# A change to a kernel

A Trainium2 kernel in raw Bass. Each change is traced through the code before it is run; then its result is given, and at the end why.

## The inputs

From the reference program:

~~~python
kernel_name = 'mk_decoder_preln_d2_seqx_r4_f9c74f'
~~~

The reference program's inputs, by name, type and shape:

~~~text
x: float32 [8, 112, 512]
ctx_2048: float32 [8, 375, 512]
pos_BxS2: int32 [8, 375]
itok_BxS_4096_4607: int32 [8, 112]
L0_attn_Wq: float32 [512, 512]
L0_attn_Wk: float32 [512, 512]
L0_attn_Wv: float32 [512, 512]
L0_attn_Wo: float32 [512, 512]
L0_xattn_wq: float32 [512, 512]
L0_xattn_bq: float32 [512]
L0_xattn_wkv: float32 [1024, 512]
L0_xattn_bkv: float32 [1024]
L0_xattn_wp: float32 [512, 512]
L0_xattn_bp: float32 [512]
L0_ffn_ln_w: float32 [512]
L0_ffn_ff_ln_w: float32 [512]
L0_ffn_wq: float32 [512, 2048]
L0_ffn_wk: float32 [512, 512]
L0_ffn_wv: float32 [512, 512]
L0_ffn_wo: float32 [2048, 512]
L0_ffn_wg: float32 [512, 16]
L0_ffn_w1: float32 [16, 512, 512]
L0_ffn_w3: float32 [16, 512, 512]
L0_ffn_w2: float32 [16, 512, 512]
L1_attn_Wq: float32 [512, 512]
L1_attn_bq: float32 [512]
L1_attn_Bq: float32 [16, 512]
L1_attn_Aq: float32 [512, 16]
L1_attn_Wk: float32 [512, 512]
L1_attn_bk: float32 [512]
L1_attn_Bk: float32 [16, 512]
L1_attn_Ak: float32 [512, 16]
L1_attn_Wv: float32 [512, 512]
L1_attn_bv: float32 [512]
L1_attn_Bv: float32 [16, 512]
L1_attn_Av: float32 [512, 16]
L1_attn_Wo: float32 [512, 512]
L1_attn_bo: float32 [512]
L1_attn_Bo: float32 [16, 512]
L1_attn_Ao: float32 [512, 16]
L1_xattn_Wq: float32 [2048, 512]
L1_xattn_Wk: float32 [512, 512]
L1_xattn_Wv: float32 [512, 512]
L1_xattn_Wo: float32 [512, 2048]
L1_xattn_q_norm_w: float32 [128]
L1_xattn_k_norm_w: float32 [128]
L1_ffn_gate_w: float32 [16, 512]
L1_ffn_w1: float32 [16, 704, 512]
L1_ffn_w2: float32 [16, 512, 352]
L1_ffn_shared_w1: float32 [1408, 512]
L1_ffn_shared_w2: float32 [512, 704]
~~~

## The kernel

This version passes the check below. Parts that the changes do not touch are left out, as marked.

~~~python
from contextlib import ExitStack
import numpy as np
import concourse.bass as bass
from concourse import mybir
F32 = mybir.dt.float32
F32R = mybir.dt.float32r
I32 = mybir.dt.int32
U32 = mybir.dt.uint32
BF16 = mybir.dt.bfloat16
ALU = mybir.AluOpType
ACT = mybir.ActivationFunctionType
AX = mybir.AxisListType
B = 8
T = 112
# ... lines 15 to 18 left out
HB = B // 2
# ... lines 20 to 27 left out
    def __init__(self, nc, ins, out, ctx):
        self.nc, self.ins, self.out = nc, ins, out
        self.scratch, self.together = {}, None
        self.x = ctx.enter_context(nc.sbuf_tensor("x_tok", [T, B, D], F32))
        self.hT_hi = ctx.enter_context(nc.sbuf_tensor("hT_hi", [128, KC, NT], F32R))
        self.hT_lo = ctx.enter_context(nc.sbuf_tensor("hT_lo", [128, KC, NT], F32R))
        self.ident = ctx.enter_context(nc.sbuf_tensor("ident", [128, 128], F32))
# ... lines 35 to 39 left out
    def __init__(self, core, name):
        self.core, self.nc, self.name, self.ctx, self.own_sems = core, core.nc, name, ExitStack(), []
        self.shared = core.together
# ... lines 43 to 56 left out
    def sb(self, name, shape, dt=F32):
        return self.ctx.enter_context(self.nc.sbuf_tensor(f"{self.name}_{name}", shape, dt))
    def psum(self, banks=8):
# ... lines 60 to 62 left out
    def sem(self, name):
        self.own_sems.append(self.nc.alloc_semaphore(f"{self.name}_{name}"))
        return self.own_sems[-1]
# ... lines 66 to 69 left out
class Together(Stage):
    def __enter__(self):
        self.ctx.__enter__()
        self.ps, self.used = self.sb_psum(), 0
        self.block = self.ctx.enter_context(self.nc.Block())
        self.core.together = self
        return self
    def __exit__(self, *a):
        self.core.together = None
        super().__exit__(*a)
    def sb_psum(self):
        return self.ctx.enter_context(self.nc.psum_tensor(f"{self.name}_psum", [128, 8, 512], F32))
# ... lines 82 to 86 left out
    def __init__(self, eng, sem):
        self.eng, self.sem, self.base, self.n = eng, sem, 0, 0
# ... lines 89 to 95 left out
        self.base, self.n = turn * per_turn + start, 0
def norm_stage(core, name, layer_norm=True, h0=None, rms_eps=None, rms_w=None, quantise=False, rows_to=None):
    with Stage(core, name) as s:
        x, ident = core.x, core.ident
# ... lines 100 to 115 left out
        ps = s.psum(2)
        rows_out = s.sem("rows_out")
        w_in, expo_set, var_ready, rstd_ready = s.sem("w_in"), s.sem("expo_set"), s.sem("var_ready"), s.sem("rstd_ready")
        h_ready, t_done, raw_ready, hi_ready, lo_ready = (s.sem(n) for n in ("h_ready", "t_done", "raw_ready", "hi_ready", "lo_ready"))
# ... lines 120 to 140 left out
            def pair(j):
                for u in range(2):
                    b = 2 * j + u
                    pool.wait_ge(hi_ready, b + 1)
                    pool.tensor_tensor(core.hT_lo[:, :, bass.ds(b * T, T)], raw[:, u, :, :],
                                       core.hT_hi[:, :, bass.ds(b * T, T)].bitcast(F32), ALU.subtract).then_inc(lo_ready, 1)
# ... lines 147 to 227 left out
            def pair(j):
                for u in range(2):
                    b = 2 * j + u
                    slot = b if rows_to is not None else u
                    pe.wait_ge(h_ready, b + 1)
                    reuse(pe, raw_ready, 2 * j)
                    for c in range(KC):
                        last = pe.transpose(ps[:, u, c * T:(c + 1) * T], h_slice(slot, c), ident[0:T, 0:T])
                    last.then_inc(t_done, 1)
# ... lines 237 to 243 left out
            def pair(j):
                for u in range(2):
                    b = 2 * j + u
                    act.wait_ge(raw_ready, b + 1)
                    act.activation(core.hT_hi[:, :, bass.ds(b * T, T)], raw[:, u, :, :], ACT.Copy).then_inc(hi_ready, 1)
# ... lines 249 to 284 left out
def reuse(eng, sem, value):
    if not isinstance(value, int) or value > 0:
        eng.wait_ge(sem, value)
def table_stage(core, name, pos, rows, cols, tables):
    half = 64
# ... lines 290 to 345 left out
    def __init__(self, s, rows, half, eps):
        self.rows, self.half, self.heads, self.eps = rows, half, 256 // half, eps
        self.straight = s.sb("straight", [rows, 2, 512])
        self.crossed = s.sb("crossed", [rows, 2, 512])
        self.z = s.sb("z", [rows, 2, 512])
        self.x_read, self.z_ready, self.z_used = s.sem("x_read"), s.sem("z_ready"), s.sem("z_used")
        if eps is not None:
            self.square = s.sb("square", [rows, 2, 512])
            self.ss = s.sb("ss", [rows, 2, self.heads])
            self.ms = s.sb("ms", [rows, 2, self.heads])
            self.rstd = s.sb("rstd", [rows, 2, self.heads])
            self.expo = s.sb("expo", [rows, self.heads])
            self.expo_set, self.square_done, self.ss_done = s.sem("expo_set"), s.sem("square_done"), s.sem("ss_done")
            self.ms_ready, self.rstd_done = s.sem("ms_ready"), s.sem("rstd_done")
        self.added = s.sem("rope_added")
# ... lines 361 to 406 left out
def context_stage(core, name, wk, wv, k_to, v_to, biases=None, tables=None, eps=None):
# ... lines 408 to 426 left out
        ps = s.psum()
# ... lines 428 to 581 left out
def route_stage(core, name, w_route, top_k, renormalise, routing, h_rows, acc, acc_from_x):
    with Stage(core, name) as s:
        E, W = N_ROUTED, routing.n_items
# ... lines 585 to 596 left out
        before = s.sb("before", [128, 128])
# ... lines 598 to 602 left out
        first = s.sb("first", [1, E])
# ... lines 604 to 609 left out
        ps = s.psum()
        ROUTE, PLACE, TOTAL = 0, 1, 2
        g_in, x_out, pads_out, comb_out = (s.sem(n) for n in ("g_in", "x_out", "pads_out", "comb_out"))
        g_hi_ready, g_lo_ready, routed, ex_ready, ex_done, made, dve_order, chosen, placed, comb_ready = (
            s.sem(n) for n in ("g_hi_ready", "g_lo_ready", "routed", "ex_ready", "ex_done", "made", "dve_order",
                               "chosen", "placed", "comb_ready"))
# ... lines 616 to 743 left out
def shared_and_route_stage(core, name, w_up, w_down, experts, chunks, to, w_route, top_k, routing, h_rows):
    with Stage(core, name) as s:
# ... lines 746 to 748 left out
        offs = [sum(chunks[:c]) for c in range(n_c)]
# ... lines 750 to 762 left out
        E, W = N_ROUTED, routing.n_items
# ... lines 764 to 775 left out
        before = s.sb("before", [128, 128])
# ... lines 777 to 781 left out
        first = s.sb("first", [1, E])
# ... lines 783 to 788 left out
        ps = s.psum()
# ... lines 790 to 796 left out
        g_hi_ready, g_lo_ready, routed, ex_ready, ex_done, made, dve_order, chosen, placed, comb_ready = (
            s.sem(n) for n in ("g_hi_ready", "g_lo_ready", "routed", "ex_ready", "ex_done", "made", "dve_order",
                               "chosen", "placed", "comb_ready"))
        block = s.block()
        n_zero = 11
        items = 2 * n_c
# ... lines 803 to 1077 left out
    def __init__(self, core, ctx, name, top_k):
        nc = core.nc
        self.n_items = (TT * top_k + N_ROUTED - 1 + 1) // 4 * 4 + 2
        assert self.n_items >= TT * top_k + N_ROUTED - 1
        self.pos = ctx.enter_context(nc.sbuf_tensor(f"{name}_pos", [128, TT, N_ROUTED], F32))
        self.ticks = ctx.enter_context(nc.sbuf_tensor(f"{name}_ticks", [1, self.n_items + 6], I32))
        self.place_no = ctx.enter_context(nc.sbuf_tensor(f"{name}_place_no", [128, (TT + 1) * 128], F32))
class Tick:
    def __init__(self, eng, routing, j):
        word = eng.value_load(routing.ticks[0:1, bass.ds(j + 3, 1)], min_val=0, max_val=2 ** 23 - 1)
        self.e, self.which, self.due = word % 16, (word // 16) % 8, (word // 128) % 2
        self.e_before, self.which_before, self.due_before = (word // 256) % 16, (word // 4096) % 8, (word // 32768) % 2
        self.e_next, self.which_next = (word // 65536) % 16, (word // 2 ** 20) % 8
def routed_expert_stage(core, name, routing, w_up, w_down, chunks, h_rows, acc, x_after):
    with Stage(core, name) as s:
        E, W = N_ROUTED, routing.n_items
        n_c, hid = len(chunks), sum(chunks)
        full = sum(c == 128 for c in chunks)
        offs = [sum(chunks[:c]) for c in range(n_c)]
# ... lines 1097 to 1102 left out
        rows = s.sb("rows", [128, 4, D + E])
# ... lines 1104 to 1118 left out
        ps = s.psum()
# ... lines 1120 to 1122 left out
        made, dve_order, onehot_ready, listed, idx_ready, h_transposed, h_hi_ready, h_ready = (
            s.sem(n) for n in ("made", "dve_order", "onehot_ready", "listed", "idx_ready", "h_transposed", "h_hi_ready", "h_ready"))
        gather_held, add_held, all_added = s.sem("gather_held"), s.sem("add_held"), s.sem("all_added")
        gathered, added = s.sems("gathered", 2), s.sems("added", 2)
        gu_done, gate_ready, act_ready, back_ready, a_transposed, a_hi_ready, a_ready, y_done, y_ready, x_in = (
            s.sem(n) for n in ("gu_done", "gate_ready", "act_ready", "back_ready", "a_transposed", "a_hi_ready", "a_ready",
                               "y_done", "y_ready", "x_in"))
# ... lines 1130 to 1142 left out
        def run(eng, tick):
            def peeled(ticks):
                for j in ticks:
                    tick(j, j % 4, lambda d: j + d if 0 <= j + d < W else None, Tick(eng, routing, j))
            peeled(range(-3, 8))
            with eng.Fori(2, (W + 2) // 4) as q:
                for j, u in ((4 * q, 0), (4 * q + 2, 2)):
                    now = Tick(eng, routing, j)
                    with eng.If(now.which_before != TT):
                        tick(j, u, lambda d: j + d, now)
                        tick(j + 1, u + 1, lambda d: j + 1 + d, Tick(eng, routing, j + 1))
# ... lines 1154 to 1385 left out
        self.ps = self.ctx.enter_context(self.nc.psum_tensor(f"{self.name}_psum", [128, 8, 512], F32))
        self.parts = {}
        return self
    def part(self, name, **programs):
        self.parts[name] = programs
# ... lines 1391 to 1398 left out
    def run(self, order):
        block = self.ctx.enter_context(self.nc.Block())
        @block.sync
        def _(sp):
            self.play(sp, "sync", order)
        @block.gpsimd
        def _(pool):
            self.play(pool, "gpsimd", order)
        @block.vector
        def _(dve):
            self.play(dve, "vector", order)
        @block.scalar
        def _(act):
            self.play(act, "scalar", order)
        @block.tensor
        def _(pe):
            self.play(pe, "tensor", order)
class RopeQkvPart:
    def __init__(self, g, name, half, eps, wq, wk, wv, q_to, k_to, v_to, q_tables, k_tables, tables_from=None):
        core, ps = g.core, g.ps
        n_blocks, n_rot, n_items = 6, 5 * TT, 6 * TT
# ... lines 1420 to 1439 left out
        self.steps = n_items + LR + 1
        weights = [core.ins[wq][n] for n in range(4)] + [core.ins[wk], core.ins[wv]]
# ... lines 1442 to 1547 left out
        def gpsimd(pool):
# ... lines 1549 to 1551 left out
            for step in range(self.steps):
# ... lines 1553 to 1566 left out
                        pool.tensor_tensor(zh, zh, rstd[:, r, :].unsqueeze(2).to_broadcast([128, heads, 2 * half]), ALU.mult).then_inc(z_ready, 1)
# ... lines 1568 to 1574 stand in the diff
        self.w_hi = w_hi = g.sb(f"{name}_w_hi", [128, 3, KC, D], F32R)
        self.w_lo = w_lo = g.sb(f"{name}_w_lo", [128, 3, KC, D], F32R)
        b_col = g.sb(f"{name}_b_col", [128, 2, KC]) if biases else None
# ... lines 1578 to 1592 left out
        order = [("weight", 0), ("weight", 1)] + [("group", i) for i in range(4)] + [("weight", 2)]
# ... lines 1594 to 1596 left out
        self.steps, self.first_half = len(order), 15
# ... lines 1598 to 1646 left out
        def gpsimd(pool):
            for kind, n in order:
                if kind == "weight" and n > 0:
                    for c in range(KC):
                        pool.wait_ge(hi_ready, KC * n + c + 1)
                        pool.tensor_tensor(w_lo[:, n % 3, c, :], w_raw[:, n % 2, c, :], w_hi[:, n % 3, c, :].bitcast(F32),
                                           ALU.subtract).then_inc(w_ready[n], 1)
                yield
# ... lines 1655 to 1689 left out
        def tensor(pe):
            seen = set()
            for kind, i in order:
                if kind == "weight":
                    n = i
                    if lora:
# ... lines 1696 to 1698 left out
                        for c in range(KC):
                            bank = lora_banks[c] if n < 3 else banks[c % n_b]
# ... lines 1701 to 1704 left out
                            pe.matmul(ps[:, bank, :], lora_b[:, n % 2, c * 128:(c + 1) * 128], lora_a[:, n % 2, :],
                                      start=True, stop=True).then_inc(lora_done, 1)
# ... lines 1707 to 1712 stand in the diff
                    if n not in seen:
                        pe.wait_ge(w_ready[n], k + 1)
                    if n < 2:
                        tok, cols = slice(half * HALF, (half + 1) * HALF), slice(j * 128, (j + 1) * 128)
# ... lines 1717 to 1728 left out
        g.part(name, sync=sync, scalar=scalar, gpsimd=gpsimd, vector=vector, tensor=tensor)
# ... lines 1730 to 1732 left out
class SelfAttentionPart:
    def __init__(self, g, name, dh, made_by, q_at, k_at, v_at, heads, scale, s_banks, t_banks, o_banks, mask=None, mask_op=None):
        core, ps = g.core, g.ps
        group, W = 4, 2
        n_items = heads // group
        n_steps = n_items // W
# ... lines 1739 to 1745 stand in the diff
        v = g.sb(f"{name}_v", [T, 2, n_kv * (dh + 1) + 128])
        p = g.sb(f"{name}_p", [T, RING, group, T])
        pt = g.sb(f"{name}_pt", [T, W, group, T])
        mask_sb = g.sb(f"{name}_mask", [T, T]) if mask else None
        mx = g.sb(f"{name}_mx", [T, RING, group])
        rinv = g.sb(f"{name}_rinv", [T, 2, group])
        O_RING, per_group = 4, 512 // (group * dh)
        self.o = o = g.sb(f"{name}_o", [T, O_RING, 512])
        self.evacs_per_group, self.o_ring = per_group, O_RING
        qk_in, v_in = g.sems(f"{name}_qk_in", 2), g.sems(f"{name}_v_in", 2)
        ones_set, mask_in = g.sem(f"{name}_ones_set"), g.sem(f"{name}_mask_in")
        s_done, mask_done, mx_ready, less_ready, exp_done, t_done, pt_ready, pv_done, rinv_ready, o_evac = (
            g.sem(f"{name}_{n}") for n in ("s_done", "mask_done", "mx_ready", "less_ready", "exp_done", "t_done", "pt_ready",
                                           "pv_done", "rinv_ready", "o_evac"))
        self.o_evac, self.o_used = o_evac, None
        n_all = B * n_steps
        N_S, N_T, N_O = len(s_banks), len(t_banks), len(o_banks)
# ... lines 1763 to 1767 left out
        def kv_of(n, j):
            return 4 * j + n if dh == 32 else n
        def pair(step, lag=0):
            at = step - lag
            return [(W * at + u, W * at + u - at // n_steps * n_items) for u in range(W)] if 0 <= at < n_all else []
# ... lines 1773 to 1800 left out
        def gpsimd(pool):
            pool.memset(v[:, :, :], 1.0).then_inc(ones_set, 1)
            yield
            yield
            for step in range(n_all + LE):
                for i, n in pair(step) if mask else []:
                    pool.wait_ge(mx_ready, i + 1)
                    pool.tensor_tensor(p[:, i % RING, :, :], p[:, i % RING, :, :], mx[:, i % RING, :].unsqueeze(2).to_broadcast([T, group, T]),
                                       ALU.subtract).then_inc(less_ready, 1)
                yield
        def tensor(pe):
# ... lines 1812 to 1817 stand in the diff
                    if step % n_steps == 0:
                        pe.wait_ge(qk_in[b % 2], (b // 2 + 1) * 32)
                    reuse(pe, mask_done if mask else less_ready, both[-1][0] - N_S + 1)
                    for j in range(group):
                        for i, n in both:
                            rows, (c_q, c_k) = rows_of(n), chunks_of(n, j)
                            last = pe.matmul(ps[0:T, s_banks[i % N_S], j * T:(j + 1) * T], q[rows, b % 2, c_q, :],
                                             k[rows, b % 2, c_k, :], start=True, stop=True)
# ... lines 1826 to 1837 stand in the diff
                    pe.wait_ge(pt_ready, i + 1)
                    reuse(pe, o_evac, i - N_O + 1)
                    for j in range(group):
                        first = kv_of(n, j) * (dh + 1)
                        last = pe.matmul(ps[0:T, o_banks[i % N_O], j * 128:(j + 1) * 128], pt[:, i % W, j, :],
                                         v[:, b % 2, first:first + 128], start=True, stop=True)
                    last.then_inc(pv_done, 1)
                yield
        def vector(dve):
            if mask:
                dve.wait_ge(mask_in, 16)
# ... lines 1849 to 1854 stand in the diff
                    out = ps[0:T, o_banks[i % N_O], :].rearrange("p (g e) -> p g e", e=128)
                    dve.reciprocal(rinv[:, i % 2, :], out[:, :, dh]).then_inc(rinv_ready, 1)
                    dve.wait_ge(rinv_ready, i + 1)
                    if part == 0:
                        reuse(dve, self.o_used, unit - O_RING + 1)
                    if dh == 32:
                        to = o[:, unit % O_RING, :].rearrange("p (c r d) -> p c r d", r=4, d=dh)[:, :, n, :]
                    else:
# ... lines 1863 to 1882 stand in the diff
            yield
            for step in range(n_all + LE):
                for i, n in pair(step, LT):
                    act.wait_ge(t_done, i + 1)
                    reuse(act, pv_done, i - W + 1)
                    src = ps[0:T, t_banks[i % N_T], 0:group * T].rearrange("p (i t) -> p i t", i=group)
                    act.copy(pt[:, i % W, :, :], src).then_inc(pt_ready, 1)
                for i, n in pair(step):
                    act.wait_ge(less_ready, i + 1)
                    act.activation(p[:, i % RING, :, :], p[:, i % RING, :, :], ACT.Exp, scale=scale).then_inc(exp_done, 1)
                yield
        g.part(name, sync=sync, gpsimd=gpsimd, tensor=tensor, vector=vector, scalar=scalar)
class CrossAttentionPart:
    def __init__(self, g, name, dh, q_at, k_at, v_at, key_chunks, scale, s_banks, t_banks, o_banks, W):
        core, ps = g.core, g.ps
        n_items = 16
        S, nch = sum(key_chunks), len(key_chunks)
        row_groups = 128 // dh
# ... lines 1901 to 1919 stand in the diff
        mx = g.sb(f"{name}_mx", [T, RING, 1])
        rsum = g.sb(f"{name}_rsum", [T, 2, n_items])
# ... lines 1922 to 1927 stand in the diff
        self.o_evac, self.o_used = o_evac, None
# ... lines 1929 to 1932 left out
        def items(step, lag=0):
            at = step - lag
            return [W * at + u for u in range(W)] if 0 <= at < n_all else []
        def sync(sp):
            yield
            def load_qk(b):
# ... lines 1939 to 1941 left out
                for cols, src in k_at(b):
                    sp.dma_start(k[:, u, :, cols], src.rearrange("(c p) t -> p c t", p=128)).then_inc(qk_in[u], 16)
# ... lines 1944 to 1950 stand in the diff
                             q_at(0)[c * n_q * 128:(c + 1) * n_q * 128].rearrange("(c p) t -> p c t", p=128)).then_inc(first_in[c], 16)
                for cols, src in k_at(0):
                    sp.dma_start(k[:, 0, c, cols], src[c * 128:(c + 1) * 128]).then_inc(first_in[c], 16)
# ... lines 1954 to 1956 left out
            for step in range(n_all + LE):
                b, n = step // n_steps + 1, step % n_steps
                if b < B and n == (1 if b == 1 else 0):
                    load_qk(b)
# ... lines 1961 to 1970 stand in the diff
                        pe.wait_ge(first_in[h // 4], 16 * (1 + n_k))
                    elif h == 0:
                        pe.wait_ge(qk_in[b % 2], ((b - 1) // 2 + 1) * 16 * (1 + n_k))
# ... lines 1974 to 2017 stand in the diff
                    reuse(dve, exp_done, i - RING + 1)
# ... lines 2019 to 2024 stand in the diff
            yield
            for step in range(n_all + LE):
                for t in items(step, LT):
                    act.wait_ge(t_done, t + 1)
# ... lines 2029 to 2034 left out
                    last.then_inc(pt_ready, 1)
                for i in items(step):
                    b, h, r = i // n_items, i % n_items, i % RING
# ... lines 2038 to 2048 stand in the diff
# ... lines 2049 to 2052 left out
        hi_ready, self.ready = g.sem(f"{name}_hi_ready"), g.sem(f"{name}_ready")
# ... lines 2054 to 2072 left out
        g.part(name, sync=sync, scalar=scalar, vector=vector)
class OutNormPart:
    def __init__(self, g, name, attention, n_k, w_hi, w_lo, weights_ready, banks, free=None, bias=None, quantise_in=False, norm="ln",
                 h0=None, rms_w=None, rms_eps=1e-5, rows_to=None, h=None):
        core, ps, x = g.core, g.ps, g.core.x
        o, n_o = attention.o, attention.o_ring
# ... lines 2079 to 2098 left out
        vec_in, bias_added, expo_set, oq_ready, t_done, hi_ready, lo_ready, mm_done, h0_added, added, h_ready, ht_done, ht_hi_ready, ht_ready = (
            g.sem(f"{name}_{n}") for n in ("vec_in", "bias_added", "expo_set", "oq_ready", "t_done", "hi_ready", "lo_ready", "mm_done",
                                           "h0_added", "added", "h_ready", "ht_done", "ht_hi_ready", "ht_ready"))
        dve_order, var_ready, rstd_ready = (g.sem(f"{name}_{n}") for n in ("dve_order", "var_ready", "rstd_ready"))
        rows_out = g.sems(f"{name}_rows_out", 2)
        self.ht_ready, attention.o_used = ht_ready, (oq_ready if quantise_in else t_done)
# ... lines 2105 to 2110 left out
        self.steps = 1 + (B - 1) * stride + LOW + 1
# ... lines 2112 to 2132 left out
        def gpsimd(pool):
            pool.memset(expo[:, :], -0.5).then_inc(expo_set, 1)
            def phase(b, at):
                if at == ADD or at == NORM and two_norms:
                    j = n_pow * b + int(at == NORM)
                    if j == 0:
                        pool.wait_ge(expo_set, 1)
                    pool.wait_ge(var_ready, j + 1)
                    pool.tensor_tensor(rstd[:, j % 2, :], var_eps[:, j % 2, :], expo[:, :], ALU.pow).then_inc(rstd_ready, 1)
            yield from each(pool, phase)
# ... lines 2143 to 2292 left out
        g.part(name, sync=sync, gpsimd=gpsimd, scalar=scalar, vector=vector, tensor=tensor)
class ReadyGemmPart:
    def __init__(self, g, name, w, scale, bias, ht_ready, to, banks, stage):
        core, ps = g.core, g.ps
# ... lines 2297 to 2299 left out
        self.steps = 8
# ... lines 2301 to 2319 left out
        def vector(dve):
            for i in range(8):
# ... lines 2322 to 2326 left out
                dve.tensor_scalar(stage[:, i % 4, :], ps[:, banks[i % len(banks)], 0:HALF], scale[:, m:m + 1], b_col[:, m:m + 1],
# ... lines 2328 to 2335 stand in the diff
        order.append("a")
        done_a += 1
        while done_p < left_p and done_p * 6 < left_p * done_a:
# ... lines 2339 to 2345 stand in the diff
    for _ in range(then // 2):
        order += ["o"] * (2 if done_o + 2 <= n_o else 0) + ["then"]
        done_o += 2
    order += ["o"] * (n_o - min(done_o, n_o)) + ["then"] * (then - then // 2)
    return order
class ContextPart:
    def __init__(self, g, name, wk, wv, k_to, v_to, biases, k_banks, v_banks):
        core, ps = g.core, g.ps
# ... lines 2354 to 2370 left out
        self.steps = 1 + B * KC
# ... lines 2372 to 2452 left out
        def tensor(pe):
            yield
            def step(b, n):
# ... lines 2456 to 2461 left out
                cols = slice(n * 128, (n + 1) * 128)
# ... lines 2463 to 2470 left out
                             lambda k: (w_hi[:, 1, k, :], w_lo[:, 1, k, :]), KC).then_inc(v_mm, 1)
# ... lines 2472 to 2478 stand in the diff
        mv = g.sb(f"{name}_mv", [T, 2, 2])
# ... lines 2480 to 2482 left out
        x_in = g.sems(f"{name}_x_in", 2)
        made, expo_set, stats_done, mv_done, var_ready, rstd_ready, h_ready, t_done, hi_ready, lo_ready = (
            g.sem(f"{name}_{n}") for n in ("made", "expo_set", "stats_done", "mv_done", "var_ready", "rstd_ready", "h_ready",
                                           "t_done", "hi_ready", "lo_ready"))
        self.made, self.t_free = made, lo_ready
        view = ps[:, bank, 0:KC * T].rearrange("p (c t) -> p c t", c=KC)
        self.steps = 1 + B + 3
        def each(eng, step):
            yield
            for j in range(B + 3):
# ... lines 2493 to 2507 stand in the diff
                if b is not None:
                    pool.wait_ge(var_ready, b + 1)
                    pool.tensor_tensor(rstd[:, b % 2, :], var_eps[:, b % 2, :], expo[:, :], ALU.pow).then_inc(rstd_ready, 1)
            yield from each(pool, step)
        def vector(dve):
            def step(b, normed, _, split):
                if split is not None:
                    dve.wait_ge(hi_ready, split + 1)
                    tok = slice(split * T, (split + 1) * T)
                    dve.tensor_tensor(core.hT_lo[:, :, tok], view, core.hT_hi[:, :, tok].bitcast(F32), ALU.subtract).then_inc(lo_ready, 1)
                if normed is not None:
                    u = normed % 2
                    dve.wait_ge(rstd_ready, normed + 1)
                    reuse(dve, t_done, normed - 1)
# ... lines 2522 to 2528 stand in the diff
# ... lines 2529 to 2531 left out
# ... lines 2532 to 2538 stand in the diff
                    for c in range(KC):
                        last = pe.transpose(ps[:, bank, c * T:(c + 1) * T], h[:, normed % 2, c * 128:(c + 1) * 128], core.ident[0:T, 0:T])
                    last.then_inc(t_done, 1)
            yield from each(pe, step)
        def scalar(act):
            def step(_, __, normed, ___):
                if normed is not None:
                    act.wait_ge(t_done, normed + 1)
                    act.activation(core.hT_hi[:, :, normed * T:(normed + 1) * T], view, ACT.Copy).then_inc(hi_ready, 1)
            yield from each(act, step)
        g.part(name, sync=sync, gpsimd=gpsimd, vector=vector, tensor=tensor, scalar=scalar)
class QuantWeightPart:
    def __init__(self, g, name, src, w, wq, space_free, wq_free, hi, bank, bank_free, lo=None, scale=None):
        core, ps = g.core, g.ps
# ... lines 2553 to 2596 left out
        def tensor(pe):
# ... lines 2598 to 2601 left out
            for k in range(KC):
# ... lines 2603 to 2605 left out
                last.then_inc(t_done, 1)
                yield
        def scalar(act):
            for _ in range(10):
                yield
            for k in range(KC):
                act.wait_ge(t_done, k + 1)
                act.activation(hi[:, k, :], ps[:, bank, :], ACT.Copy).then_inc(hi_ready, 1)
                yield
        g.part(name, sync=sync, vector=vector, tensor=tensor, scalar=scalar)
def attention_order(a, o, items_per_batch, per_group, first=("a", "o", "a"), gap=1, extra=(), extra_gap=1):
    order = list(first)
    n_a, n_o = a.steps - 2, o.steps - 1
    extra = list(extra)
    done_o, credit = 0, 1.0
    for done_a in range(1, n_a + 1):
        order.append("a")
        if extra and done_a % extra_gap == 0:
            order.append(extra.pop(0))
        credit = min(credit + 1.0 / gap, 2.0)
        while done_o < n_o and credit >= 1.0:
            b, k = done_o // o.stride, min(done_o % o.stride, o.n_g - 1)
            if b < B and done_a < b * items_per_batch + (k + 1) * per_group + a.lead:
                break
            order.append("o")
            done_o, credit = done_o + 1, credit - 1.0
    return order + extra + ["o"] * (n_o - done_o)
def decoder(nc, ins, out, blocks=range(6), debug_x=None):
    with ExitStack() as ctx:
# ... lines 2635 to 2648 left out
        h0 = hold_h0.enter_context(nc.sbuf_tensor("h0", [T, B, D], F32))
        if True:
            with ExitStack() as held:
                wq = held.enter_context(nc.sbuf_tensor("x0_wq", [128, KC, D], F32R))
                wp_hi = held.enter_context(nc.sbuf_tensor("x0_wp_hi", [128, KC, D], F32R))
                wp_lo = held.enter_context(nc.sbuf_tensor("x0_wp_lo", [128, KC, D], F32R))
                q_scale = held.enter_context(nc.sbuf_tensor("x0_q_scale", [128, KC], F32))
# ... lines 2656 to 2669 left out
                with Segment(core, "self0") as g:
# ... lines 2671 to 2676 left out
                    then = ReadyGemmPart(g, "then", wq, q_scale, "L0_xattn_bq", o.ht_ready, q1, (2, 3), p.w_raw[:, 1, :, 0:HALF])
                    g.run(self_attention_order(p, a, o, then.steps))
# ... lines 2679 to 2685 stand in the diff
        with hold_h0:
# ... lines 2687 to 2693 left out
            with Segment(core, "self2") as g:
                wo = [g.sb(f"wo_{part}", [128, 16, D], F32R) for part in ("hi", "lo")]
                a = SelfAttentionPart(g, "a", *own_qkv(64, 32, 0.125, (0, 1), (2, 3), (4, 5), "causal", ALU.add))
                w = WeightSplitPart(g, "w", "L0_ffn_wo", *wo)
                o = OutNormPart(g, "o", a, 16, *wo, lambda pe, i: reuse(pe, w.ready, 2 * (i + 1) if i < 4 else 0), (6, 7),
                                norm="rms", h0=h0, rms_w="L0_ffn_ff_ln_w", rows_to=h_rows, h=w.raw[0:T, :, 0:D])
                g.run(attention_order(a, o, 4, 1, first=("a", "o", "a", "w"), gap=0.8, extra=["w"] * 8))
        if True:
            with ExitStack() as held:
                routing, acc = Routing(core, held, "r2", 4), core.dram("x_after", [NT + 128, D])
                route_stage(core, "r2", "L0_ffn_wg", 4, True, routing, h_rows, acc, True)
# ... lines 2705 to 2722 stand in the diff
            with ExitStack() as held:
# ... lines 2724 to 2829 left out
~~~

## The check

Each version is built for the chip and then run in the instruction-level simulator with its race detector on. The run must end, and the outputs must be finite and agree with the reference within bounds. A version can fail by a data race, a semaphore race, a deadlock, NaN or inf, wrong values, a read of memory that it has not written, or a refusal by the build. The simulator fills memory that was never written with NaN and refuses most reads of bytes that still belong to an earlier tile.

## Change 1, to the kernel above

~~~diff
--- before.py
+++ after.py
@@ -1568,7 +1568,7 @@
                 yield
         g.part(name, sync=sync, tensor=tensor, scalar=scalar, vector=vector, gpsimd=gpsimd)
 class QkvPart:
-    def __init__(self, g, name, weights, q_to, k_to, v_to, banks, biases=None, lora=None, lora_banks=None):
+    def __init__(self, g, name, weights, q_to, k_to, v_to, banks, biases=None, lora=None, lora_banks=None, rows=None):
         core, ps = g.core, g.ps
         n_w = len(weights)
         self.w_raw = w_raw = g.sb(f"{name}_w_raw", [128, 2, KC, D])
@@ -1707,6 +1707,8 @@
                     yield
                     continue
                 half, n, j = group(i)
+                if rows is not None and n == 0 and j == 0:
+                    pe.wait_ge(rows, HB * (half + 1))
                 reuse(pe, evac, i - n_b + 1)
                 out = ps[:, banks[i % n_b], 0:HALF] if n < 2 else ps[0:T, banks[i % n_b], :]
                 for k in range(KC):
@@ -1739,7 +1741,7 @@
         row_groups = 128 // dh
         n_kv = heads if dh == 32 else heads // 4
         cq, ck = heads // row_groups, n_kv // row_groups
-        RING, LT, LE = 6, 2, 3
+        RING, LT, LE = 6, 2, 2
         self.n_items, self.steps, self.lead = n_steps, 2 + B * n_steps + LE, LE
         q = g.sb(f"{name}_q", [128, 2, cq, T])
         k = g.sb(f"{name}_k", [128, 2, ck, T])
@@ -1812,6 +1814,12 @@
             yield
             yield
             for step in range(n_all + LE):
+                for i, n in pair(step, LT):
+                    pe.wait_ge(exp_done, i + 1)
+                    reuse(pe, pt_ready, i - N_T + 1)
+                    for j in range(group):
+                        last = pe.transpose(ps[0:T, t_banks[i % N_T], j * T:(j + 1) * T], p[:, i % RING, j, :], core.ident[0:T, 0:T])
+                    last.then_inc(t_done, 1)
                 both = pair(step)
                 if both:
                     b = step // n_steps
@@ -1826,12 +1834,6 @@
                             if j == group - 1:
                                 last.then_inc(s_done, 1)
                 for i, n in pair(step, LT):
-                    pe.wait_ge(exp_done, i + 1)
-                    reuse(pe, pt_ready, i - N_T + 1)
-                    for j in range(group):
-                        last = pe.transpose(ps[0:T, t_banks[i % N_T], j * T:(j + 1) * T], p[:, i % RING, j, :], core.ident[0:T, 0:T])
-                    last.then_inc(t_done, 1)
-                for i, n in pair(step, LT):
                     b = i // n_items
                     if n == 0:
                         pe.wait_ge(v_in[b % 2], (b // 2 + 1) * 16)
@@ -1849,6 +1851,20 @@
             yield
             yield
             for step in range(n_all + LE):
+                for i, n in pair(step):
+                    dve.wait_ge(s_done, i + 1)
+                    src = ps[0:T, s_banks[i % N_S], 0:group * T].rearrange("p (g s) -> p g s", g=group)
+                    reuse(dve, t_done, i - RING + 1)
+                    if mask:
+                        dve.tensor_tensor(p[:, i % RING, :, :], src, mask_sb[:, :].unsqueeze(1).to_broadcast([T, group, T]),
+                                          mask_op).then_inc(mask_done, 1)
+                        dve.wait_ge(mask_done, i + 1)
+                        src = p[:, i % RING, :, :]
+                    dve.tensor_reduce(mx[:, i % RING, :], src, AX.X, ALU.max).then_inc(mx_ready, 1)
+                    if not mask:
+                        dve.wait_ge(mx_ready, i + 1)
+                        dve.tensor_tensor(p[:, i % RING, :, :], src, mx[:, i % RING, :].unsqueeze(2).to_broadcast([T, group, T]),
+                                          ALU.subtract).then_inc(less_ready, 1)
                 for i, n in pair(step, LE):
                     unit, part = i // per_group, i % per_group
                     dve.wait_ge(pv_done, i + 1)
@@ -1863,20 +1879,6 @@
                         to = o[:, unit % O_RING, part * group * dh:(part + 1) * group * dh].rearrange("p (h d) -> p h d", h=group)
                     dve.tensor_tensor(to, out[:, :, 0:dh], rinv[:, i % 2, :].unsqueeze(2).to_broadcast([T, group, dh]),
                                       ALU.mult).then_inc(o_evac, 1)
-                for i, n in pair(step):
-                    dve.wait_ge(s_done, i + 1)
-                    src = ps[0:T, s_banks[i % N_S], 0:group * T].rearrange("p (g s) -> p g s", g=group)
-                    reuse(dve, t_done, i - RING + 1)
-                    if mask:
-                        dve.tensor_tensor(p[:, i % RING, :, :], src, mask_sb[:, :].unsqueeze(1).to_broadcast([T, group, T]),
-                                          mask_op).then_inc(mask_done, 1)
-                        dve.wait_ge(mask_done, i + 1)
-                        src = p[:, i % RING, :, :]
-                    dve.tensor_reduce(mx[:, i % RING, :], src, AX.X, ALU.max).then_inc(mx_ready, 1)
-                    if not mask:
-                        dve.wait_ge(mx_ready, i + 1)
-                        dve.tensor_tensor(p[:, i % RING, :, :], src, mx[:, i % RING, :].unsqueeze(2).to_broadcast([T, group, T]),
-                                          ALU.subtract).then_inc(less_ready, 1)
                 yield
         def scalar(act):
             yield
@@ -1901,19 +1903,18 @@
         kv_of = (lambda h: h) if dh == 32 else (lambda h: h // 4)
         n_kv = kv_of(n_items - 1) + 1
         cq, ck = n_items // row_groups, n_kv // row_groups
-        per_o = 512 // dh
-        n_o = n_items // per_o
+        per_unit, per_bank = 512 // dh, 4
         offs = [sum(key_chunks[:c]) for c in range(nch)]
         n_steps = n_items // W
         RING, LT = 3 * W if W > 1 else 4, 2
         LP = LT if W > 1 else LT + 1
-        LE, PT = LP + 1, 2
+        LE, PT = LP, W
         N_S, N_T, N_O, O_RING = len(s_banks), len(t_banks), len(o_banks), 4
         n_all = B * n_steps
-        self.steps, self.lead, self.evacs_per_group, self.o_ring = 2 + n_all + LE, LE, 1, O_RING
+        self.steps, self.lead, self.evacs_per_group, self.o_ring = 2 + n_all + LE, LE, per_unit // per_bank, O_RING
         q = g.sb(f"{name}_q", [128, 2, cq, T])
         k = g.sb(f"{name}_k", [128, 2, ck, S])
-        v = g.sb(f"{name}_v", [128, 2, nch, n_kv * dh])
+        v = g.sb(f"{name}_v", [128, 2, nch, n_kv * dh + 128 - dh])
         p = g.sb(f"{name}_p", [T, RING, S])
         pt = g.sb(f"{name}_pt", [128, PT, 4, T])
         neg = g.sb(f"{name}_neg", [T, RING, 1])
@@ -1922,6 +1923,7 @@
         rinv = g.sb(f"{name}_rinv", [T, 2, n_items])
         self.o = o = g.sb(f"{name}_o", [T, O_RING, 512])
         first_in, qk_in, v_in = g.sems(f"{name}_first_in", 4), g.sems(f"{name}_qk_in", 2), g.sems(f"{name}_v_in", 2)
+        pad_set = g.sem(f"{name}_pad_set")
         s_done, mx_ready, neg_ready, exp_done, t_done, pt_ready, pv_done, o_evac, rinv_ready = (
             g.sem(f"{name}_{n}") for n in ("s_done", "mx_ready", "neg_ready", "exp_done", "t_done", "pt_ready", "pv_done",
                                            "o_evac", "rinv_ready"))
@@ -1944,7 +1946,7 @@
             def load_v(b):
                 reuse(sp, pv_done, (b - 1) * n_items)
                 for c, (n, src) in enumerate(zip(key_chunks, v_at(b))):
-                    sp.dma_start(v[0:n, b % 2, c, :], src).then_inc(v_in[b % 2], 16)
+                    sp.dma_start(v[0:n, b % 2, c, 0:n_kv * dh], src).then_inc(v_in[b % 2], 16)
             n_q = cq // 4
             for c in range(4):
                 sp.dma_start(q[:, 0, c * n_q:(c + 1) * n_q, :],
@@ -1961,10 +1963,24 @@
                 if b < B and n == LP:
                     load_v(b)
                 yield
+        def gpsimd(pool):
+            if dh != 128:
+                pool.memset(v[:, :, :, n_kv * dh:], 0.0).then_inc(pad_set, 1)
+            yield
         def tensor(pe):
+            if dh != 128:
+                pe.wait_ge(pad_set, 1)
             yield
             yield
             for step in range(n_all + LE):
+                for t in items(step, LT):
+                    pe.wait_ge(exp_done, t + 1)
+                    reuse(pe, pt_ready, t - N_T + 1)
+                    for c in range(nch):
+                        n = key_chunks[c]
+                        last = pe.transpose(ps[0:n, t_banks[t % N_T], c * T:(c + 1) * T], p[:, t % RING, offs[c]:offs[c] + n],
+                                            core.ident[0:T, 0:T])
+                    last.then_inc(t_done, 1)
                 for i in items(step):
                     b, h = i // n_items, i % n_items
                     if b == 0 and h % 4 == 0:
@@ -1974,44 +1990,24 @@
                     reuse(pe, exp_done, i - N_S + 1)
                     pe.matmul(ps[0:T, s_banks[i % N_S], 0:S], q[rows_of(h), b % 2, h // row_groups, :],
                               k[rows_of(kv_of(h)), b % 2, kv_of(h) // row_groups, :], start=True, stop=True).then_inc(s_done, 1)
-                for t in items(step, LT):
-                    pe.wait_ge(exp_done, t + 1)
-                    reuse(pe, pt_ready, t - N_T + 1)
-                    for c in range(nch):
-                        n = key_chunks[c]
-                        last = pe.transpose(ps[0:n, t_banks[t % N_T], c * T:(c + 1) * T], p[:, t % RING, offs[c]:offs[c] + n],
-                                            core.ident[0:T, 0:T])
-                    last.then_inc(t_done, 1)
                 for w in items(step, LP):
                     b, h = w // n_items, w % n_items
-                    kv, col, group = kv_of(h), (h % per_o) * dh, w // per_o
+                    first, col, group = kv_of(h) * dh, (h % per_bank) * 128, w // per_bank
                     if h == 0:
                         pe.wait_ge(v_in[b % 2], (b // 2 + 1) * 16 * nch)
                     pe.wait_ge(pt_ready, w + 1)
-                    if w % per_o == 0:
+                    if w % per_bank == 0:
                         reuse(pe, o_evac, group - N_O + 1)
                     for c in range(nch):
                         n = key_chunks[c]
-                        last = pe.matmul(ps[0:T, o_banks[group % N_O], col:col + dh], pt[0:n, w % PT, c, :],
-                                         v[0:n, b % 2, c, kv * dh:(kv + 1) * dh], start=(c == 0), stop=(c == nch - 1))
+                        last = pe.matmul(ps[0:T, o_banks[group % N_O], col:col + 128], pt[0:n, w % PT, c, :],
+                                         v[0:n, b % 2, c, first:first + 128], start=(c == 0), stop=(c == nch - 1))
                     last.then_inc(pv_done, 1)
                 yield
         def vector(dve):
             yield
             yield
             for step in range(n_all + LE):
-                for w in items(step, LE):
-                    if w % per_o != per_o - 1:
-                        continue
-                    b, ob, group = w // n_items, (w % n_items) // per_o, w // per_o
-                    dve.wait_ge(pv_done, w + 1)
-                    reuse(dve, self.o_used, group - O_RING + 1)
-                    hs = slice(ob * per_o, (ob + 1) * per_o)
-                    dve.reciprocal(rinv[:, b % 2, hs], rsum[:, b % 2, hs]).then_inc(rinv_ready, 1)
-                    dve.wait_ge(rinv_ready, group + 1)
-                    dve.tensor_tensor(o[:, group % O_RING, :].rearrange("p (h d) -> p h d", h=per_o),
-                                      ps[0:T, o_banks[group % N_O], :].rearrange("p (h d) -> p h d", h=per_o),
-                                      rinv[:, b % 2, hs].unsqueeze(2).to_broadcast([T, per_o, dh]), ALU.mult).then_inc(o_evac, 1)
                 for i in items(step):
                     r = i % RING
                     dve.wait_ge(s_done, i + 1)
@@ -2019,6 +2015,21 @@
                     dve.tensor_reduce(mx[:, r, :], ps[0:T, s_banks[i % N_S], 0:S], AX.X, ALU.max).then_inc(mx_ready, 1)
                     dve.wait_ge(mx_ready, i + 1)
                     dve.tensor_scalar(neg[:, r, :], mx[:, r, :], -scale, None, ALU.mult).then_inc(neg_ready, 1)
+                for w in items(step, LE):
+                    if w % per_bank != per_bank - 1:
+                        continue
+                    b, group, unit = w // n_items, w // per_bank, w // per_unit
+                    part, first = group % (per_unit // per_bank), w % n_items - per_bank + 1
+                    hs = slice(first, first + per_bank)
+                    dve.wait_ge(pv_done, w + 1)
+                    if part == 0:
+                        reuse(dve, self.o_used, unit - O_RING + 1)
+                    dve.reciprocal(rinv[:, b % 2, hs], rsum[:, b % 2, hs]).then_inc(rinv_ready, 1)
+                    dve.wait_ge(rinv_ready, group + 1)
+                    cols = slice(part * per_bank * dh, (part + 1) * per_bank * dh)
+                    dve.tensor_tensor(o[:, unit % O_RING, cols].rearrange("p (h d) -> p h d", h=per_bank),
+                                      ps[0:T, o_banks[group % N_O], :].rearrange("p (h e) -> p h e", h=per_bank)[:, :, 0:dh],
+                                      rinv[:, b % 2, hs].unsqueeze(2).to_broadcast([T, per_bank, dh]), ALU.mult).then_inc(o_evac, 1)
                 yield
         def scalar(act):
             yield
@@ -2038,11 +2049,11 @@
                     act.wait_ge(neg_ready, i + 1)
                     reuse(act, t_done, i - RING + 1)
                     if h == 0:
-                        reuse(act, o_evac, (b - 1) * n_o)
+                        reuse(act, o_evac, (b - 1) * (n_items // per_bank))
                     act.activation(p[:, r, :], ps[0:T, s_banks[i % N_S], 0:S], ACT.Exp, bias=neg[:, r, :], scale=scale,
                                    accum_out=rsum[:, b % 2, h:h + 1]).then_inc(exp_done, 1)
                 yield
-        g.part(name, sync=sync, tensor=tensor, vector=vector, scalar=scalar)
+        g.part(name, sync=sync, gpsimd=gpsimd, tensor=tensor, vector=vector, scalar=scalar)
 class WeightSplitPart:
     def __init__(self, g, name, src, w_hi, w_lo):
         core = g.core
@@ -2328,8 +2339,8 @@
                                   ALU.mult, ALU.add).then_inc(evac, 1)
                 yield
         g.part(name, sync=sync, tensor=tensor, vector=vector)
-def self_attention_order(p, a, o, then=0):
-    order = ["a", "o"] + ["p"] * p.first_half + ["a"] + ["p"] * 3
+def self_attention_order(p, a, o, then=0, early_p=0):
+    order = ["a", "o"] + ["p"] * (p.first_half - early_p) + ["a"] + ["p"] * 3
     left_p, n_a, n_o = p.steps - p.first_half - 3, a.steps - 2, o.steps - 1
     done_a = done_o = done_p = 0
     while done_a < n_a:
@@ -2339,7 +2350,7 @@
             order.append("p")
             done_p += 1
         if done_p == left_p:
-            for _ in range(2):
+            for _ in range(3):
                 if done_o < 4 * B and done_a >= (done_o // 4 + 1) * a.n_items + a.lead:
                     order.append("o")
                     done_o += 1
@@ -2472,7 +2483,7 @@
             yield from each(pe, step)
         g.part(name, sync=sync, gpsimd=gpsimd, scalar=scalar, vector=vector, tensor=tensor)
 class FirstNormPart:
-    def __init__(self, g, name, bank):
+    def __init__(self, g, name, bank, first=True):
         core, ps, x = g.core, g.ps, g.core.x
         h = g.sb(f"{name}_h", [T, 2, D])
         stats = g.sb(f"{name}_stats", [T, 2, 6])
@@ -2493,15 +2504,16 @@
                 step(*(j - lag if 0 <= j - lag < B else None for lag in range(4)))
                 yield
         def sync(sp):
-            for u in range(2):
+            for u in range(2) if first else ():
                 sp.dma_start(x[:, u * HB:(u + 1) * HB, :],
                              core.ins["x"][u * HB:(u + 1) * HB].rearrange("b t d -> t b d")).then_inc(x_in[u], 16)
             yield
         def gpsimd(pool):
-            pool.memset(core.ident[:, :], 0.0).then_inc(made, 1)
-            pool.wait_ge(made, 1)
-            pool.affine_select(out=core.ident[:, :], in_=core.ident[:, :], compare_op=ALU.not_equal, fill=1.0,
-                               base=0, pattern=[[-1, 128]], channel_multiplier=1).then_inc(made, 1)
+            if first:
+                pool.memset(core.ident[:, :], 0.0).then_inc(made, 1)
+                pool.wait_ge(made, 1)
+                pool.affine_select(out=core.ident[:, :], in_=core.ident[:, :], compare_op=ALU.not_equal, fill=1.0,
+                                   base=0, pattern=[[-1, 128]], channel_multiplier=1).then_inc(made, 1)
             pool.memset(expo[:, :], -0.5).then_inc(expo_set, 1)
             pool.wait_ge(expo_set, 1)
             def step(b, *_):
@@ -2522,7 +2534,8 @@
                     dve.tensor_scalar(h[:, u, :], x[:, normed, :], mv[:, u, 0:1], rstd[:, u, :], ALU.subtract, ALU.mult).then_inc(h_ready, 1)
                 if b is not None:
                     u = b % 2
-                    dve.wait_ge(x_in[b // HB], 16)
+                    if first:
+                        dve.wait_ge(x_in[b // HB], 16)
                     dve.bn_stats(stats[:, u, :], x[:, b, :]).then_inc(stats_done, 1)
                     dve.wait_ge(stats_done, b + 1)
                     dve.bn_aggr(mv[:, u, :], stats[:, u, :]).then_inc(mv_done, 1)
@@ -2532,7 +2545,7 @@
         def tensor(pe):
             def step(_, __, normed, ___):
                 if normed is not None:
-                    if normed == 0:
+                    if normed == 0 and first:
                         pe.wait_ge(made, 2)
                     pe.wait_ge(h_ready, normed + 1)
                     reuse(pe, lo_ready, normed)
@@ -2679,7 +2692,7 @@
                 with Segment(core, "cross1") as g:
                     a = CrossAttentionPart(g, "a", 32, lambda b: q1[b], lambda b: [(slice(0, C), k_ctx[b])],
                                            lambda b: [v_ctx[b, c, 0:CT, :] for c in range(CCH)], [CT] * CCH, 32.0 ** -0.5,
-                                           (0, 1, 2, 3), (4, 5), (6,), 2)
+                                           (0, 1, 2), (3, 4), (5, 6), 2)
                     o = OutNormPart(g, "o", a, KC, wp_hi, wp_lo, lambda pe, i: None, (7, 7), bias="L0_xattn_bp", quantise_in=True,
                                     norm="ln_rms", h0=h0, rms_w="L0_ffn_ln_w")
                     g.run(attention_order(a, o, 8, 8, gap=0.85))
@@ -2705,18 +2718,18 @@
                 routed_expert_stage(core, "e2", routing, "L0_ffn_w13", "L0_ffn_w2", [128] * 4, h_rows, acc, True)
         if 3 in blocks:
             pre = "L1_attn_"
-            norm_stage(core, "n3")
             with Segment(core, "self3") as g:
+                n = FirstNormPart(g, "n", 3, first=False)
                 p = QkvPart(g, "p", [pre + "W" + c for c in "qkvo"], q32, k32, v_self, (0, 1),
                             biases=[pre + "b" + c for c in "qkv"], lora=[(pre + "B" + c, pre + "A" + c) for c in "qkvo"],
-                            lora_banks=(4, 5, 6, 7))
+                            lora_banks=(4, 5, 6, 7), rows=n.t_free)
                 def banks_free(pe):
                     pe.wait_ge(p.evac, p.groups)
                     pe.wait_ge(p.lora_added, 4 * KC)
                 a = SelfAttentionPart(g, "a", *head_qkv(p), 32.0 ** -0.5, (2, 3), (4, 5), (6, 7))
                 o = OutNormPart(g, "o", a, KC, p.w_hi[:, 0, :, :], p.w_lo[:, 0, :, :],
                                 lambda pe, i: reuse(pe, p.w_ready[3], 0 if i else KC), (0, 1), free=banks_free, bias=pre + "bo")
-                g.run(self_attention_order(p, a, o))
+                g.run(["n"] * 4 + ["p"] + ["n"] * 4 + ["p"] + ["n"] * 4 + self_attention_order(p, a, o, early_p=2))
         if 4 in blocks:
             pre = "L1_xattn_"
             cheld = ExitStack()
~~~

### Trace

1. Hunks in order.
- `QkvPart`: new `rows`, and a PE wait `rows >= HB*(half+1)` at groups with n=0, j=0.
- `SelfAttentionPart`: LE 3→2. PE runs transposes, then scores, then PV. DVE reduces before it evacuates.
- `CrossAttentionPart`: `per_bank=4`, LE=LP, PT=W. `v` is padded by 128-dh columns and memset on Pool (`pad_set`). PV writes 128 columns, and `o_evac` counts banks.
- `self_attention_order`: `early_p`, and three "o" per "a".
- `FirstNormPart`: `first=False` drops the x load, the identity build and their waits.
- cross1: banks (0,1,2),(3,4),(5,6).
- self3: `norm_stage` becomes part "n" on bank 3, interleaved with "p".

2. `rows`. The source is `n.t_free = lo_ready`, one increment per batch from DVE, in order. Group 0 waits for 4, which covers batches 0..3, the 448 tokens of half 0. `lo_ready` b+1 follows `dve.wait_ge(hi_ready, split + 1)`, so both hT_hi and hT_lo are written. The half-1 group waits for 8. `group(i)` is left out. `first_half = 15` equals 2+4+1+8: weights 0, 1, 2 and twelve groups of half 0. Weight 3 reuses slot `n % 3` = 0, so it must come after the half-1 q groups. The three "p" after the second "a" are therefore groups 12, 13, 14, and group 12 carries the wait for 8.

3. Does bank 3 clash between n and a's scores (s_banks (2,3))? The order is 12 n with 2 p, then a, o, 13 p, a, 3 p, then a's step 0, since a yields twice first. PE has passed `lo_ready >= 8` in group 12 before the first score. By then the ACT and DVE reads of `view` are complete, not merely issued. That wait closes it. The LoRA products of weights 0..2 use banks 4..7, and p and o use 0 and 1. Weight 2's LoRA reads precede `w_ready[2]`, which the v groups wait for.

4. Part n with `first=False`. `steps = 1 + 8 + 3` = 12 and the order holds 4+4+4. `x_in` and `made` have neither incrementer nor waiter now. `core.ident` and `core.x` come from earlier blocks. `expo` is still memset and waited for. At n step j, DVE's split is j-3, waiting on ACT's hi of the previous step, while PE transposes j-2 after `lo_ready` j-2, supplied by that same DVE step first. No cycle appears. Pool in p's weight 1 waits for `hi_ready` of weight 1, which needs no later n step. Generators shorter than their step count already exist (`FirstNormPart.sync` yields once), so cross's one-yield `gpsimd` is accepted.

5. Self attention, LE=2, two items per step. At step s PE transposes items 2s-4 and 2s-3 after exp_done from step s-2. `reuse(pt_ready, i-1)` needs the copies of step s-1. Scores wait for `less_ready` (or `mask_done`) 2s, which the reductions of step s-1 supply. PV waits for `pt_ready` of the same step; ACT copies first in its step and needs `t_done`, already issued ahead on PE, and `pv_done` of the step before. `o_evac` i-1 was given in step s-1. DVE in step s reduces first (`s_done` comes before PV on PE), then waits for `pv_done` of the same step. First trips: steps 0 and 1 only score; step 2 transposes 0,1, scores 4,5, does PV 0,1 and evacuates 0,1. Item 6 at step 3 needs t_done 1, given in step 2. Last trip: step n_all+1 has no scores and drains. No cycle.

6. Output ring in `self_attention_order`, dh=32: a batch is two steps and one unit. Unit 4 is first evacuated at step 10 and needs batch 0 consumed. p finishes at done_a=6, and "o" runs at up to three per a once done_a >= 2(b+1)+2. The last evacuation of batch b is step 2b+3, completed at done_a=2b+4. Batch 0 has its four o steps by done_a=7. Closed by those counts.

7. Cross, dh=32, W=2. PV item w reads `first:first+128`; the largest first is 480, ending at 608 = 512+96, the width of v. Columns 0..511 come from DMA under `v_in`, 512..607 from the memset under `pad_set`; the two writes are disjoint. Destination columns `(h % 4)*128` fit a bank. Four closed accumulation groups share the bank: each starts after the previous stopped, and the Trainium skill's PSUM page says `first_mm` clears bits, not data, so finished columns survive. The extra columns are finite and DVE reads only `0:dh`. Pool's memset touches SBUF only.

8. Cross counts. Group g opens at step 2g+2 and needs group g-2 evacuated, whose evacuation step is 2g-1. With one bank, g-1 is evacuated at 2g+1, still earlier. Scores with three banks: item 2s+1 waits for exp_done 2s-1, given in step s-1. The guard on `rsum` is `(b-1)*4` bank evacuations, all of batch b-2. `evacs_per_group` = 4 matches four increments per 512-column unit. For `o`, part 0 waits for `o_used` and the later parts fill the same unit. With W=1, PT=1 and LP=3, the ACT copy of t=s-2 would need PV of s-3, which PE issues in that step after its transposes; PV s-3 needs a copy from the previous step. No cycle. The ACT line guarding `pt` is left out.

9. Banks in cross1: a uses 0..6, o uses 7 twice. Every bank differs. v grows by 96*4*2*CCH bytes, and self3 by about 4 KiB for `h`; the totals cannot be formed.

10. self2: can PE in "o" wait for a `w.ready` whose increment is later in the order? The o step for (b,k) is now allowed at `done_a >= 4b + k + 1 + 2`, one a earlier than before, while each "w" still follows its own a. A group i<4 needs 2(i+1), so group 3 needs 8. If w gives one increment per step after its prologue, 8 is reached at done_a=8. If group 3's matmul fell at done_a=7, PE would wait while DVE sat at a's next `s_done`, a hang. The o lag, its stride and w's increments are left out, so this stays a possible risk, not a finding.

11. `attention_order` otherwise: evacuation and `lead` moved together, so o reads remain behind `o_evac`, and in self2 o_used is met at the same distance.

12. Weighing: no printed line gives a fault. The riskiest new access is a's score write to bank 3 after n's reads, closed by `pe.wait_ge(rows, HB * (half + 1))` at group 12. The residual doubt is the self2 interleave of w and o. If anything fails, a deadlock there is likeliest. The forecast is a pass.

Verdict before the run: it passes the check (chance of passing: 70 in 100).

### Result

The version deadlocked.

~~~text
DeadlockException: Deadlock detected!
simulate(): machine quiescent with 5 timeline(s) still parked — deadlock:
  Core 0: DVE waits for PE, PE waits for DVE.
  The program has branches, so an instruction said to be still to come may never run.
  Core 0: DVE is stuck at I-2346 (EventSemaphore, just before kernel.py:2338): self0_then_mm_done (Sem154) is 4 and must be >= 5. PE I-3721 (Matmult, kernel.py:255) would add 1, but comes 8 instructions after I-3713, where PE is stuck; 3 more instructions would add to it.
  Core 0: PE is stuck at I-3713 (EventSemaphore, just before kernel.py:255): self0_o_ht_ready (Sem147) is 7 and must be >= 8. DVE I-2358 (TensorTensor, kernel.py:2189) would add 1, but comes 8 instructions after I-2346, where DVE is stuck.
  Core 0: SP is stuck at I-1629 (DMACopy, kernel.py:2317): self0_then_evac (Sem155) is 4 and must be >= 5. DVE I-2347 (TensorScalarPtr, kernel.py:2338) would add 1, but comes 1 instruction after I-2346, where DVE is stuck; 3 more instructions would add to it.
  Core 0: PL is stuck at I-3766 (EventSemaphore, just before kernel.py:55): barrier_Pool_Activation_PE_DVE_SP_gather (Sem96) is 1 and must be >= 4. ACT I-3770 (Drain, just before kernel.py:2053) would add 1, but comes 1 instruction after I-3758, where ACT is stuck; 102 more instructions would add to it.
  ... the rest is left out
~~~

## Trying a fix

DVE waits for `self0_then_mm_done` 5 (4 reached); PE, before that product, waits for `self0_o_ht_ready` 8 (7 reached), which DVE gives only later. So an "o" step runs after the fifth "then". The message is cut. The tail of `self_attention_order` appends two "o" or none, yet always adds 2 to `done_o`; one remaining step is lost. Likely with two a-steps per batch, `range(2)` from `done_a` 6 to 19 gave 28; lead 2 and `range(3)` give 3, 6, 9, 12, 15, 16, 19, 20, 23, 24, 27, 28, 31, an odd start. An even `n_o` then loses its last step, likely played as a leftover. The repair must count what it appends; restoring `range(2)` would only hide this. Other printed orders count exactly.

~~~diff
--- before.py
+++ after.py
@@ -2356,6 +2356,7 @@
                     done_o += 1
     for _ in range(then // 2):
-        order += ["o"] * (2 if done_o + 2 <= n_o else 0) + ["then"]
-        done_o += 2
+        more = max(0, min(2, n_o - done_o))
+        order += ["o"] * more + ["then"]
+        done_o += more
     order += ["o"] * (n_o - min(done_o, n_o)) + ["then"] * (then - then // 2)
     return order
~~~

Every "o" now enters the order whatever the parity, and all precede the fifth "then", so `ht_ready` 8 comes before DVE waits for product 5. The first four "then" need no more than before and start after at least as many "o". No tile or semaphore is added. The main risk is a fault hidden behind self0: in self2, `lead` 2 brings "o" one a-step nearer to the "w" steps; cross1 and self3 are also unproven. Chance of passing: 66 in 100.

The patched version deadlocked.

~~~text
DeadlockException: Deadlock detected!
simulate(): machine quiescent with 7 timeline(s) still parked — deadlock:
  Core 0: PE waits for DVE, DVE waits for PE.
  The program has branches, so an instruction said to be still to come may never run.
  Core 0: PE is stuck at I-10511 (EventSemaphore, just before kernel.py:2268): self2_w_ready (Sem119) is 7 and must be >= 8. DVE I-9132 (TensorTensor, kernel.py:2082) would add 1, but comes 11 instructions after I-9113, where DVE is stuck.
  Core 0: DVE is stuck at I-9113 (EventSemaphore, just before kernel.py:1859): self2_a_s_done (Sem106) is 14 and must be >= 15. PE I-10549 (Matmult, kernel.py:1832) would add 1, but comes 34 instructions after I-10511, where PE is stuck; 49 more instructions would add to it.
[cut]
~~~

### A second try, on top of the first

The self0 fault is gone: the first cause holds, and a second deadlock, hidden by it, shows in self2, the risk of step 10. PE's "o" waits for `self2_w_ready` 8 and has 7. DVE, which owes the eighth, waits for `self2_a_s_done` 15 and has 14, so PE stands after seven "a" of the loop. By then the order holds one "w" in `first` and seven from `extra`; they gave 7, so the first "w" likely gives none. Group 3 needs `2 * (i + 1)` = 8. `LE` 3 to 2 lowers `a.lead`, which admits each "o" one "a" earlier. The repair owes a "w" before that point: moving one from `extra` into `first` keeps nine and the shorter lead. The message is cut at [cut].

~~~diff
--- before.py
+++ after.py
@@ -2712,5 +2712,5 @@
                 o = OutNormPart(g, "o", a, 16, *wo, lambda pe, i: reuse(pe, w.ready, 2 * (i + 1) if i < 4 else 0), (6, 7),
                                 norm="rms", h0=h0, rms_w="L0_ffn_ff_ln_w", rows_to=h_rows, h=w.raw[0:T, :, 0:D])
-                g.run(attention_order(a, o, 4, 1, first=("a", "o", "a", "w"), gap=0.8, extra=["w"] * 8))
+                g.run(attention_order(a, o, 4, 1, first=("a", "o", "a", "w", "w"), gap=0.8, extra=["w"] * 7))
         if True:
             with ExitStack() as held:
~~~

After seven "a" of the loop nine "w" precede the waiting "o", so DVE gives the eighth `w.ready` before its next wait for scores. The total of nine stays, and `w.raw` is read earlier relative to the writes of `h` into it, which is the safe direction. Part w's own waits on loads are left out but move with its steps. The remaining risk is self3, with its "n" interleave, and later segments that no run has reached. Chance of passing: 77 in 100.

The patched version passed the check.

The run confirms both patches together: self0 and self2 end with outputs in bounds, though the patched version was not run on a chip. It does not show that the first "w" gives no increment, or that `n_o` is even; both rest on left-out lines. It does show that `n_o - done_o` was odd and below 8 at the tail in self0, since the first patch alters the order in no other case. The patch cures both faults, adds no wait and keeps the change. It moves one "w" of self2 ahead of the loop.

## Why change 1 failed

An order must not put a step that waits ahead of the step that gives the increment when the giving engine cannot reach that step without the waiting engine. Before the change, two "o" per "a" kept `done_o` even in self0, and lead 3 let one more "w" come before the same "o" in self2. A chip would hang too: the engines wait on semaphores in program order, and the Trainium skill's hang page names unsatisfiable waits as a cause.

The trace in hindsight. Step 6 is where the trace fell short of the first fault. It counted the main loop ("up to three per a") only for the output ring, and stopped before the tail. `n_o` is not printed, but with a remainder below 8 the printed tail is safe only when that remainder is even, and `range(3)` no longer keeps `done_o` even. The trace also did not check the "then" part's need for `o.ht_ready`, although `then.steps` is passed in the self0 call. self3 passes no `then`, so its tail loses nothing.

Step 10 named the second fault, with its group, its count and the "a" at which PE would stop, but left it as a risk because lines were left out. The second run bears it out. Step 12 then ranked that deadlock likeliest and still forecast a pass. It was wrong to leave self2 as the only residual doubt: the first run stopped in self0, at an order built by the printed tail. The patched version completes self2 with one "w" moved ahead of the loop, which meets the very count that step 10 gave.

To carry over. When a change alters how many steps a schedule builder takes per turn, or how early it admits them, run its remainder code with the new final count, odd remainders included, and check that no step is lost. Then check that each step that gives an increment comes before the step that waits for it, or that its engine can reach it without the waiting engine.
